# A change to a kernel

A Trainium2 kernel in Tile. Each change is traced through the code before it is run; then its result is given, and at the end why.

## The inputs

From the reference program:

~~~python
kernel_name = 'mk_seq_postln_d1_jaxref_r4_1a40e1'
_drawn_inputs = setup_inputs
def setup_inputs(seed: int=0):
    np.random.seed(seed)
    _w = jnp.asarray
    def _L0_attn_setup():
        import jax, jax.numpy as jnp
        import numpy as np
        import math
        B, N, E, D = (4, 2048, 256, 64)
        key = jax.random.key(seed)
        kx, kq, kk, kv, ko = jax.random.split(key, 5)
        x = jax.random.normal(kx, (B, N, E), dtype=jnp.float32)
        wq = jnp.sign(jax.random.normal(kq, (D, E), dtype=jnp.float32)) / math.sqrt(E)
        wk = jnp.sign(jax.random.normal(kk, (D, E), dtype=jnp.float32)) / math.sqrt(E)
        wv = jnp.sign(jax.random.normal(kv, (D, E), dtype=jnp.float32)) / math.sqrt(E)
        wo = jnp.sign(jax.random.normal(ko, (E, D), dtype=jnp.float32)) / math.sqrt(D)
        return {'x': x, 'wq': wq, 'wk': wk, 'wv': wv, 'wo': wo}
    _L0_attn_in = _L0_attn_setup()
    def _L0_ffn_setup():
        import jax, jax.numpy as jnp
        import numpy as np
        D_IN, D_HID = (256, 1024)
        def _ternary(key, shape):
            return jax.random.randint(key, shape, -1, 2).astype(jnp.float32)
        def _tlin(x, w, s):
            return jnp.einsum('bsi,oi->bso', x, w) * s
        key = jax.random.key(seed)
        ks = jax.random.split(key, 12)
        inv = lambda fan: 1.0 / np.sqrt(fan).astype(np.float32)
        return {'x': jax.random.normal(ks[0], (4, 512, D_IN), dtype=jnp.float32), 'w1_w': _ternary(ks[1], (D_HID, D_IN)), 'w1_s': jax.random.uniform(ks[2], (D_HID,), dtype=jnp.float32) * inv(D_IN), 'w2_w': _ternary(ks[3], (D_HID, D_IN)), 'w2_s': jax.random.uniform(ks[4], (D_HID,), dtype=jnp.float32) * inv(D_IN), 'h1_w': _ternary(ks[5], (D_HID, D_HID)), 'h1_s': jax.random.uniform(ks[6], (D_HID,), dtype=jnp.float32) * inv(D_HID), 'h2_w': _ternary(ks[7], (D_HID, D_HID)), 'h2_s': jax.random.uniform(ks[8], (D_HID,), dtype=jnp.float32) * inv(D_HID), 'w3_w': _ternary(ks[9], (D_IN, D_HID)), 'w3_s': jax.random.uniform(ks[10], (D_IN,), dtype=jnp.float32) * inv(D_HID)}
    _L0_ffn_in = _L0_ffn_setup()
    _d = {'L0_attn_x': _L0_attn_in['x'], 'L0_attn_wq': _L0_attn_in['wq'], 'L0_attn_wk': _L0_attn_in['wk'], 'L0_attn_wv': _L0_attn_in['wv'], 'L0_attn_wo': _L0_attn_in['wo'], 'L0_ffn_w1_w': _L0_ffn_in['w1_w'], 'L0_ffn_w1_s': _L0_ffn_in['w1_s'], 'L0_ffn_w2_w': _L0_ffn_in['w2_w'], 'L0_ffn_w2_s': _L0_ffn_in['w2_s'], 'L0_ffn_h1_w': _L0_ffn_in['h1_w'], 'L0_ffn_h1_s': _L0_ffn_in['h1_s'], 'L0_ffn_h2_w': _L0_ffn_in['h2_w'], 'L0_ffn_h2_s': _L0_ffn_in['h2_s'], 'L0_ffn_w3_w': _L0_ffn_in['w3_w'], 'L0_ffn_w3_s': _L0_ffn_in['w3_s']}
    _x0 = _d['L0_attn_x']
    _d['L0_attn_x'] = jax.random.normal(jax.random.fold_in(jax.random.key(seed), 1), (1, 4096, 256), dtype=_x0.dtype)
    del _x0
    return _d
def setup_inputs(seed=0):
    import zlib
    import numpy as np
    out = dict(_drawn_inputs(seed))
    spreads = {}
    factors = {'L0_ffn_w1_w': 8.0,
     'L0_ffn_w1_s': 8.0,
     'L0_ffn_w2_w': 8.0,
     'L0_ffn_w2_s': 8.0,
     'L0_ffn_h1_w': 8.0,
     'L0_ffn_h1_s': 8.0,
     'L0_ffn_h2_w': 8.0,
     'L0_ffn_h2_s': 8.0,
     'L0_ffn_w3_w': 8.0,
     'L0_ffn_w3_s': 8.0}
    for name, (base, spread) in spreads.items():
        noise = np.random.default_rng([zlib.crc32(name.encode()), seed]).standard_normal(out[name].shape)
        drawn = base * np.exp(spread * noise) if base else spread * noise
        out[name] = jnp.asarray(drawn.astype(out[name].dtype))
    for name, factor in factors.items():
        out[name] = (out[name] * factor).astype(out[name].dtype)
    return out
~~~

## The kernel

This version passes the check below. Parts that the changes do not touch are left out, as marked.

~~~python
import functools
import math
from collections import deque
from contextlib import ExitStack
import concourse.bass as bass
import concourse.tile as tile
from concourse import mybir
from concourse.masks import make_identity
from concourse._compat import with_exitstack
F32 = mybir.dt.float32
FR = mybir.dt.float32r
BF = mybir.dt.bfloat16
I32 = mybir.dt.int32
AF = mybir.ActivationFunctionType
ALU = mybir.AluOpType
AX = mybir.AxisListType
PSUM = bass.MemoryType.PSUM
DRAM = bass.MemoryType.DRAM
P = 128
B = 32
NTOK = 4096
E = 256
D = 64
H = 1024
T = 512
NT = NTOK // T
NP = NT // 2
NS = T // P
KE = E // P
KH = H // P
HK = KH // 2
EPS = 1e-5
WARM = 8
CSCALE = math.sqrt(3.0 / D)
SPREAD = 2.0**5
S1, S2, S3, S4, A11, A12, A22 = range(7)
@with_exitstack
def block_kernel(ctx: ExitStack, tc: tile.TileContext, a: dict, out: bass.AP):
    nc = tc.nc
    cp = ctx.enter_context(tc.tile_pool(name="const", bufs=1))
    def const(name, shape, dt=F32):
        return cp.tile(shape, dt, tag=name, name=name)
    s1 = const("s1", [P, KH])
# ... lines 44 to 51 left out
    row = const("row", [1, P])
    m2hi = const("m2hi", [P, E], FR)
    m2lo = const("m2lo", [P, E], FR)
    flag = const("flag", [1, 1], I32)
    def rstd_of(pool, mv, tag, n=NS):
        r = pool.tile([P, NS], F32, tag=f"r{tag}", name=f"r{tag}")
        nc.vector.tensor_scalar(r[:, :n], mv[:, :n, 1], EPS, None, ALU.add)
        nc.gpsimd.tensor_tensor(r[:, :n], r[:, :n], mhalf[:, :n], ALU.pow)
        return r
    fast = ExitStack()
    fast.enter_context(tc.manual_schedule())
    dp = fast.enter_context(tc.tile_pool(name="dram", bufs=1, space=DRAM))
    bp = fast.enter_context(tc.tile_pool(name="banks", bufs=1, space=PSUM))
    wp = fast.enter_context(tc.tile_pool(name="weights", bufs=1))
    p1 = fast.enter_context(tc.tile_pool(name="one", bufs=1))
    p2 = fast.enter_context(tc.tile_pool(name="two", bufs=2))
    p3 = fast.enter_context(tc.tile_pool(name="three", bufs=3))
    bank = [bp.tile([P, T], F32, tag=f"bank{i}", name=f"bank{i}") for i in range(8)]
# ... lines 70 to 73 left out
    def weight(name, shape):
        return wp.tile(shape, FR, tag=name, name=name)
# ... lines 76 to 81 left out
    fb = [wp.tile([P, HK, T], F32, tag=f"f{i}", name=f"f{i}") for i in range(6)]
    ops = [(weight(f"hi{i}", [P, HK, T]), weight(f"lo{i}", [P, HK, T])) for i in range(3)]
    xT = wp.tile([P, 2, KE, T], F32, tag="xT", name="xT")
    sw = [
        dp.tile([7, 2, P, HK, T // 2], F32, tag=f"sw{i}", name=f"sw{i}") for i in range(2)
    ]
    x2 = {}
    def load_x(t):
        x = p2.tile([P, NS, E], F32, tag="x", name=f"x{t}")
        for g in range(NS // 2):
            c = slice(2 * g, 2 * g + 2)
            nc.sync.dma_start(out=x[:, c, :], in_=a["x"][t][:, c, :])
        return x
    def attention_out(t):
        ps = []
        for g in range(NS // 2):
            po = aux[g].rearrange("p (j e) -> p j e", j=2)
            for j in range(2):
                q = stk[t][:, (2 * g + j) * P : (2 * g + j + 1) * P]
                nc.tensor.matmul(po[:, j, :], q, m2hi, start=True, stop=False)
                nc.tensor.matmul(po[:, j, :], q, m2lo, start=False, stop=True)
            ps.append(po)
        return ps
    def norm_stats(us, mv, s0):
        st = p2.tile([P, 2, 6], F32, tag="bn", name="bn")
        for j, u in enumerate(us):
            nc.vector.bn_stats(st[:, j, :], u)
        for j in range(len(us)):
            nc.vector.bn_aggr(mv[:, s0 + j, :], st[:, j, :])
    def attend_norm(t, x, ps, pool):
        mv = p2.tile([P, NS, 2], F32, tag="mv1", name=f"mv1_{t}")
        y = pool.tile([P, NS, E], F32, tag=f"x2_{t // 2 % 2}", name=f"x2_{t}", bufs=2)
        r = {}
        x2[t] = y
        def add(g, j=slice(0, 2)):
            u = x[:, 2 * g : 2 * g + 2, :][:, j, :]
            nc.vector.tensor_tensor(u, u, ps[g][:, j, :], ALU.add)
        def stats(g):
            norm_stats([x[:, 2 * g + j, :] for j in range(2)], mv, 2 * g)
        def root(g):
            r[g] = rstd_of(p2, mv[:, 2 * g : 2 * g + 2, :], "a", 2)
        def norm(s, engine=nc.vector):
            engine.tensor_scalar(
                y[:, s, :], x[:, s, :], mv[:, s, 0:1],
                r[s // 2][:, s % 2 : s % 2 + 1], ALU.subtract, ALU.mult,
            )
        return add, stats, root, norm
    def turn_on_pe(t, slot):
        hi, lo = slot
        j = t % 2
        def turn(s0, s1):
            for k in range(KE):
                for s in range(s0, s1):
                    nc.tensor.transpose(
                        aux[k][:, s * P : (s + 1) * P], x2[t][:, s, k * P : (k + 1) * P], ident
                    )
        def split(s0, s1):
            c = slice(s0 * P, s1 * P)
            for k in range(KE):
                h = hi[:, 2 * j + k, c]
                nc.scalar.copy(h, aux[k][:, c])
                nc.vector.tensor_tensor(
                    lo[:, 2 * j + k, c], aux[k][:, c], h.bitcast(F32), ALU.subtract
                )
        return turn, split
    moves = deque()
    def move_blocks(t, x):
        n = P // B
        for k in range(KE):
            c = xT[:, t % 2, k, :].rearrange("p (s t) -> p s t", s=NS)
            for i in range(n):
                for q in range(n):
                    moves.append(
                        functools.partial(
                            (nc.sync, nc.gpsimd)[len(moves) % 2].dma_start,
                            out=c[i * B : (i + 1) * B, :, q * B : (q + 1) * B],
                            in_=x[q * B : (q + 1) * B, :, k * P + i * B : k * P + (i + 1) * B],
                        )
                    )
    def move(n):
        for _ in range(min(n, len(moves))):
            moves.popleft()()
    taken = [1]
    def next_slot():
        s = ops[taken[0] % 3]
        taken[0] += 1
        return s
    def convert(src):
        hi, lo = next_slot()
        for h in range(2):
            c = slice(2 * h, 2 * h + 2)
            nc.scalar.copy(hi[:, c, :], src[:, c, :])
            nc.vector.tensor_tensor(
                lo[:, c, :], src[:, c, :], hi[:, c, :].bitcast(F32), ALU.subtract
            )
        return hi, lo
    MOVES = 14
    FILL = {2: 2.0, 3: 4.0, 4: 1.5, 5: 3.5}
    PLACE = {A11: (0, 0), A12: (HK, 0), A22: (HK, T)}
    ORDER = [A11, A12, S2, S1, S3, A22, S4]
    wanted = deque((p, layer, m, h) for p in range(NP) for layer in range(2) for m in ORDER for h in range(2))
    held = deque()
    HELD = 5
    def block(layer, m, h):
        k0, o0 = PLACE[m]
        c = slice(o0 + h * T // 2, o0 + (h + 1) * T // 2)
        return a[f"h{layer + 1}"][:, k0 : k0 + HK, c]
    copies = deque((layer, m, h) for layer in range(2) for m in PLACE for h in range(2))
    products = [0]
    COPY = (*range(8, 14), *range(15, 21))
    def copy():
        layer, m, h = copies.popleft()
        nc.sync.dma_start(out=sw[layer][m, h], in_=block(layer, m, h))
    def fetch():
        while wanted and len(held) < HELD:
            p, layer, m, h = wanted.popleft()
            w = p1.tile([P, HK, T // 2], FR, tag="ws", name=f"ws{m}", bufs=HELD)
            if p == 0 and m in PLACE:
                nc.gpsimd.dma_start(out=w, in_=block(layer, m, h))
            else:
                nc.sync.dma_start(out=w.bitcast(F32), in_=sw[layer][m, h])
            held.append(w)
    def product(ps, part, start):
        for h in range(2):
            w = held.popleft()
            for o in range(2):
                for k in range(HK):
                    for i in range(2):
                        nc.tensor.matmul(
                            ps[2 * h + o], w[:, k, o * P : (o + 1) * P], part[i][:, k, :],
                            start=start and k == 0 and i == 0, stop=k == HK - 1 and i == 1,
                            skip_group_check=True,
                        )
        fetch()
        products[0] += 1
        if products[0] in COPY:
            copy()
        move(MOVES)
    def plus(dst, u, v, op=ALU.add, engine=nc.vector):
        engine.tensor_tensor(dst, u, v, op)
    background = deque()
    owed = [0.0]
    checks_due = [0]
    def fill(us):
        if checks_due[0] > 0:
            checks_due[0] -= 1
            check_job()
            us -= 1.4
        owed[0] = min(owed[0] + us, us)
        while background and owed[0] > 0:
            cost, job = background.popleft()
            owed[0] -= cost
            job()
        if not background:
            owed[0] = 0.0
    def square_layer(xb, first, sc, tail):
        ba, bb, bc, bd, b5, b6 = xb
        def gelu(dst, src, o):
            nc.scalar.activation(dst, src, AF.Gelu, scale=sc[:, o : o + 1])
        def both(h):
            c = slice(2 * h, 2 * h + 2)
            plus(ba[:, c], bb[:, c], ba[:, c], ALU.subtract)
            plus(b5[:, c], bd[:, c], ba[:, c], ALU.subtract)
        def c11(o):
            plus(b6[:, o], b6[:, o], be[o])
            gelu(b6[:, o], b6[:, o], o)
        def c22(o):
            plus(bb[:, o], bb[:, o], be[o])
            gelu(bb[:, o], bb[:, o], HK + o)
        def c12(o):
            plus(ba[:, o], ba[:, o], be[o])
            gelu(ba[:, o], ba[:, o], o)
        both(0)
        product(al, first[0], True)
        tail()
        both(1)
        t2 = convert(b5)
        for h in range(2):
            c = slice(2 * h, 2 * h + 2)
            plus(bb[:, c], bd[:, c], bb[:, c], ALU.subtract)
        for o in range(HK):
            nc.scalar.copy(b6[:, o], al[o])
        product(be, first[1], True)
        t1 = convert(ba)
        for h in range(2):
            c = slice(2 * h, 2 * h + 2)
            plus(bc[:, c], bc[:, c], b5[:, c], ALU.subtract)
        for o in range(HK):
            c11(o)
        product(al, t2, False)
        t3 = convert(bb)
        fill(FILL[2])
        for o in range(HK):
            nc.scalar.copy(ba[:, o], al[o])
        product(be, t1, True)
        t4 = convert(bc)
        fill(FILL[3])
        product(al, t3, False)
        x22 = convert(bd)
        fill(FILL[4])
        for o in range(HK):
            nc.scalar.copy(bb[:, o], al[o])
        for o in range(HK):
            c22(o)
        product(al, t4, False)
        n1 = convert(b6)
        fill(FILL[5])
        for o in range(HK):
            gelu(b5[:, o], al[o], HK + o)
        product(be, x22, False)
        n2 = convert(b5)
        for o in range(3):
            c12(o)
        return (b6, ba, b5, bb, bc, bd), (n1, n2), functools.partial(c12, 3)
    att = ExitStack()
    q1 = att.enter_context(tc.tile_pool(name="att1", bufs=1))
    q2 = att.enter_context(tc.tile_pool(name="att2", bufs=2))
    wkv = q1.tile([P, KE, P], F32, tag="wkv", name="wkv")
    wo = q1.tile([D, E], F32, tag="wo", name="wo")
    es = q1.tile([D, 2, D], F32, tag="es", name="es")
    warm = q1.tile([P, T], BF, tag="warm", name="warm")
    nc.vector.memset(warm, 0.0)
    nc.scalar.dma_start(out=wkv, in_=a["wkv"])
    xt = [fb[t // 2][:, 2 * (t % 2) : 2 * (t % 2) + 2, :] for t in range(NT)]
    last = {}
    for t in range(NT):
        for c in (slice(0, T // 2), slice(T // 2, T)) if t == 0 else (slice(0, T),):
            queue = nc.scalar if t == 1 else nc.sync
            last[t] = queue.dma_start(out=xt[t][:, :, c], in_=a["xt"][t][:, :, c])
    make_identity(nc, ident)
# ... lines 312 to 315 left out
    nc.scalar.dma_start(out=wo, in_=a["wo"])
    def raw_blocks(layer, k, raw, queue=nc.sync):
        w = a[f"h{layer + 1}"]
        for j in range(2):
            d = queue.dma_start(
                out=raw[:, 2 * j : 2 * j + 2, :].rearrange("p b o -> p (b o)"),
                in_=w[:, k + j * HK, :],
            )
        return d
    def sums(layer, k, raw):
        a11, a21, a12, a22 = (raw[:, i, :].bitcast(F32) for i in range(4))
        if layer == 0 and k < 2:
            so = [
                p1.tile([P, HK, T // 2], FR, tag="ws", name=f"so{layer}", bufs=HELD)
# ... lines 330 to 332 left out
        else:
            so = [
                p1.tile([P, 2, T], FR, tag="so", name=f"so{layer}", bufs=2) for _ in range(2)
            ]
        v = [s[:, i, :] for s in so for i in range(2)]
        def store(i):
            nc.gpsimd.dma_start(
                out=sw[layer][2 * i : 2 * i + 2, :, :, k, :].rearrange("m h p o -> p m h o"),
                in_=so[i].bitcast(F32).rearrange("p m (h o) -> p m h o", h=2),
            )
        def first():
            plus(v[0], a21, a22)
            plus(v[1], v[0].bitcast(F32), a11, ALU.subtract)
            store(0)
        def second():
            plus(v[2], a11, a21, ALU.subtract)
            plus(v[3], a12, v[1].bitcast(F32), ALU.subtract)
            store(1)
        return first, second
    xTr = xT.rearrange("p j k t -> p (j k) t")
    raws = fb[4], fb[5], xTr, fb[3]
# ... lines 354 to 359 left out
    def after(name, dst, t):
        tc.add_manual_dep(
            nc.gpsimd.dma_start(out=dst, in_=a[name]).ins, last[t].ins.name,
            mybir.DependencyInfo(mybir.DependencyClass.Sync, mybir.DependencyReason.DATA),
            reason="after what is needed first",
        )
    after("wq", wq, 4)
# ... lines 367 to 374 left out
    def acc():
        turn_of_acc[0] += 1
        return bank[(turn_of_acc[0] - 1) % 6]
    pw = acc()
    for _ in range(WARM):
        nc.tensor.matmul(pw, warm[:, :P], warm, start=True, stop=True)
    pe = aux[0][:, :D]
    xh, xl, kv, pq = {}, {}, {}, {}
    def keys_values(t):
        x = xt[t]
        hi, lo = ops[t % 6 // 2]
        c = slice(2 * (t % 2), 2 * (t % 2) + 2)
        xh[t], xl[t] = hi[:, c, :], lo[:, c, :]
        pk = acc().rearrange("p (s c) -> p s c", s=NS)
        for s in range(NS):
            for k in range(KE):
                nc.tensor.matmul(
                    pk[:, s, :], x[:, k, s * P : (s + 1) * P], wkv[:, k, :],
                    start=(k == 0), stop=(k == KE - 1),
                )
        kv[t] = q2.tile([P, NS, P], F32, tag="kv", name=f"kv{t}")
        nc.scalar.copy(xh[t], x)
        nc.scalar.copy(kv[t], pk)
        nc.vector.tensor_tensor(xl[t], x, xh[t].bitcast(F32), ALU.subtract)
    def energy(t):
        for s in range(NS):
            nc.tensor.matmul(
                pe[:D], kv[t][:, s, :D], kv[t][:, s, D:P],
                start=(t == 0 and s == 0), stop=(t == NT - 1 and s == NS - 1),
            )
    def queries(t, ks=range(KE)):
        if t not in pq:
            pq[t] = acc()
        for k in ks:
            for i, part in enumerate((xh[t], xl[t])):
                nc.tensor.matmul(
                    pq[t], wq[:, k, :], part[:, k, :],
                    start=(k == 0 and i == 0), stop=(k == KE - 1 and i == 1),
                )
    qf = {}
    def stack(t):
        nc.scalar.copy(stk[t], pq[t])
        if t < DIRECT or t >= LATE:
            nc.vector.tensor_tensor(
                stk[t][D:P], pq[t][D:P], stk[t][D:P].bitcast(F32), ALU.subtract
            )
        else:
            qf[t] = q1.tile([P, T], F32, tag="qf", name=f"qf{t}")
            nc.scalar.copy(qf[t][D:P], pq[t][D:P])
    def stack_lo(t):
        nc.gpsimd.tensor_tensor(
            stk[t][D:P], qf[t][D:P], stk[t][D:P].bitcast(F32), ALU.subtract
        )
    EARLY = 2
    DIRECT = 3
    LATE = 6
    for t in range(NT):
        keys_values(t)
        if t > 0:
            energy(t - 1)
        if NT - 1 - EARLY <= t < NT - 1:
            queries(t - NT + 1 + EARLY)
            stack(t - NT + 1 + EARLY)
        if t >= NT - 4:
            if t % 2 == 0:
                early = sums(0, t // 2 - 2, raws[t // 2 - 2])
            early[t % 2]()
    queries(2, (0,))
    energy(NT - 1)
    for j in range(2):
        nc.scalar.mul(es[:, j, :], pe[:D, :], CSCALE)
    queries(2, (1,))
    pm = aux[1][:, :E]
    nc.tensor.matmul(pm, es.rearrange("e c d -> e (c d)"), wo, start=True, stop=True)
    nc.scalar.copy(m2hi, pm)
    nc.vector.tensor_tensor(m2lo, pm, m2hi.bitcast(F32), ALU.subtract)
    stack(2)
    queries(3)
    queries(4)
    po = attention_out(0)
    stack(3)
    stack_lo(3)
    stack(4)
    for t in range(5, NT):
        queries(t)
        if t < LATE:
            stack(t)
    add, stats, root, norm = attend_norm(0, xs[0], po, p2)
    for j in range(2):
        add(0, j)
    stats(0)
    root(0)
    stack_lo(4)
    for j in range(2):
        add(1, j)
    norm(0)
    norm(1)
    stats(1)
    root(1)
    stack_lo(5)
    slot = next_slot()
    turn, split = turn_on_pe(0, slot)
    turn(0, 2)
    split(0, 2)
    norm(2)
    norm(3)
    for t in range(LATE, NT):
        stack(t)
    def gate_products(ps, w, o, slot, j, c=slice(0, T)):
        for k in range(KE):
            for i, part in enumerate(slot):
                nc.tensor.matmul(
                    ps[:, c], w[:, k, o * P : (o + 1) * P], part[:, 2 * j + k, c],
                    start=(k == 0 and i == 0), stop=(k == KE - 1 and i == 1),
                )
    def gate(i, xb):
        j, o = divmod(i, KH)
        pa, pb = ring[i % 3]
        g = xb[2 * (o // HK) + j][:, o % HK]
        nc.scalar.activation(g, pa, AF.Silu, scale=s1[:, o : o + 1])
        nc.vector.scalar_tensor_tensor(g, pb, s2[:, o : o + 1], g, ALU.mult, ALU.mult)
    steps = {}
    xb = (fb[0], fb[1], fb[2], fb[3], fb[4], fb[5])
    for o in range(3):
        for ps, w in zip(ring[o], (w1, w2)):
# ... lines 500 to 507 left out
    late = fast.enter_context(tc.tile_pool(name="late", bufs=2))
    po = attention_out(1)
    add, stats, root, norm = attend_norm(1, xs[1], po, p2)
    raw_blocks(0, 3, raws[3])
    nc.gpsimd.dma_start(out=w3, in_=a["w3"])
    gate(0, xb)
    gate(1, xb)
    add(0)
    gate(2, xb)
    add(1)
    for g in range(2):
        stats(g)
        root(g)
    turn, split = turn_on_pe(1, slot)
    for i in range(3, 2 * KH):
        for ps, w in zip(ring[i % 3], (w1, w2)):
            gate_products(ps, w, i % KH, slot, i // KH)
        gate(i, xb)
        if i == 3:
            for s in range(NS):
# ... lines 528 to 536 left out
        if i == 4:
            first = [convert(xb[0])]
        if i == 8:
            first.append(convert(xb[2]))
        if i in (6, 7, 9, 10):
            if i in (6, 9):
                later = sums(0, i // 3, raws[i // 3])
            later[i % 3]()
        if i == 7:
            raw_blocks(1, 0, xTr, nc.gpsimd)
            xs[2] = load_x(2)
            xs[3] = load_x(3)
        if i == 10:
            fetch()
        if i == 14:
            raw_blocks(1, 1, stacks[:, 0:4, :], nc.gpsimd)
    later_raws = xTr, stacks[:, 0:4, :]
    def second_sums(k):
        both = []
        def begin():
            both.extend(sums(1, k, later_raws[k % 2]))
            both[0]()
        def end():
            both[1]()
            if k + 2 < HK:
                raw_blocks(1, k + 2, later_raws[k % 2], nc.gpsimd)
        return [(1.4, begin), (1.4, end)]
    for _, job in second_sums(0):
        job()
    CH = 1024
    checks = [(a["wq"], wq, KE * P)] + [
        (a[n], w, w.shape[1] * w.shape[2]) for n, w in (("w1", w1), ("w2", w2), ("w3", w3))
    ]
    pieces = [
        (src, w, c, min(CH, n - c)) for src, w, n in checks for c in range(0, n, CH)
    ] + [(a[n], None, c, CH) for n in ("h1", "h2") for c in range(0, KH * H, CH)]
    assert all(n <= CH for *_, n in pieces)
    ND = len(pieces) + 4
    differ = p1.tile([P, ND], F32, tag="differ", name="differ")
    mag = p1.tile([P, 2], F32, tag="mag", name="mag")
    mag3 = p1.tile([P, 2, 2], F32, tag="mag3", name="mag3")
    magr = p1.tile([P, 2, 2], FR, tag="magr", name="magr")
    def stage(i):
        src, w, c, n = pieces[i]
        st = p1.tile([P, CH], F32, tag="so", name="stage", bufs=2)
        nc.gpsimd.dma_start(out=st[:, :n], in_=src.rearrange("p k o -> p (k o)")[:, c : c + n])
        return st
    def compare(i, st):
        src, w, c, n = pieces[i]
        if w is not None:
            nc.vector.scalar_tensor_tensor(
                st[:, :n], st[:, :n], 0.0,
                w.rearrange("p k o -> p (k o)")[:, c : c + n].bitcast(F32),
                ALU.add, ALU.not_equal, accum_out=differ[:, i : i + 1],
            )
            return
        layer = int(src is a["h2"])
        m = mag[:, layer : layer + 1]
        if c == 0:
            nc.vector.tensor_reduce(m, st, AX.X, ALU.max, apply_absolute_value=True)
            nc.vector.tensor_scalar(mag3[:, layer, 0:1], m, 1.0, None, ALU.mult)
            nc.vector.tensor_scalar(mag3[:, layer, 1:2], m, 3.0, None, ALU.mult)
            nc.vector.tensor_copy(magr[:, layer, :], mag3[:, layer, :])
            nc.vector.tensor_tensor(
# ... lines 601 to 608 left out
    mvo = p1.tile([P, NT * NS, 2], F32, tag="mvo", name="mvo")
    def last_products(i, part, s):
        ps = (al, be)[i // 2][s]
        k0 = (0, HK, HK, 0)[i]
        for k in range(HK):
            for q in range(2):
                nc.tensor.matmul(
                    ps[:, :E], part[q][:, k, s * P : (s + 1) * P], w3[:, k0 + k, :],
                    start=i % 2 == 0 and k == 0 and q == 0,
                    stop=i % 2 == 1 and k == HK - 1 and q == 1, skip_group_check=True,
                )
    def take(t, s, engine=nc.gpsimd):
        ps = (al, be)[t % 2][s]
        y = x2[t]
        d = p2.tile([P, E], F32, tag="d", name=f"d{t}", bufs=4)
        nc.vector.tensor_tensor(d, ps[:, :E], s3, ALU.mult)
        engine.tensor_tensor(y[:, s, :], y[:, s, :], d, ALU.add)
# ... lines 626 to 628 left out
        def root(ss):
            norm_stats([y[:, s, :] for s in ss], mvo[:, t * NS : (t + 1) * NS, :], ss[0])
            rs = rstd_of(
                p3, mvo[:, t * NS + ss[0] : t * NS + ss[-1] + 1, :], "o", len(ss)
            )
            r.update({s: rs[:, i : i + 1] for i, s in enumerate(ss)})
        def norm(s, engine=nc.vector):
            engine.tensor_scalar(
                y[:, s, :], y[:, s, :], mvo[:, t * NS + s, 0:1], r[s],
                ALU.subtract, ALU.mult,
            )
        def store(s0, s1, queue=nc.sync):
            queue.dma_start(out=out[t][:, s0:s1, :], in_=y[:, s0:s1, :])
        return root, norm, store
    def end_jobs(t, engine=nc.gpsimd, queue=nc.gpsimd):
        root, norm, store = out_norm(t)
        def half(s):
            root([s, s + 1])
            for i in (s, s + 1):
                norm(i, engine)
            if s:
                store(0, NS, queue)
        return [(1.3, functools.partial(half, s)) for s in (0, 2)]
    def attend_jobs(t):
        add, stats, root, norm = steps[t]
        def half(g):
            stats(g)
            root(g)
            for s in (2 * g, 2 * g + 1):
                norm(s, nc.gpsimd)
        def turn(s):
            for i in (s, s + 1):
                nc.vector.transpose(xs[t][:, i, :], x2[t][:, i, :])
            if s:
                move_blocks(t, xs[t])
        return (
            [(1.3, functools.partial(half, g)) for g in range(2)],
            [(0.8, functools.partial(turn, s)) for s in (0, 2)],
        )
    staged = deque()
    def next_check():
        i = next_check.done
        if len(staged) == 2 or (staged and staged[-1][0] == len(pieces) - 1):
            compare(*staged.popleft())
        if next_check.done < len(pieces):
            staged.append((i, stage(i)))
            next_check.done += 1
    next_check.done = 0
    check_job = next_check
    most = p1.tile([P, 4], F32, tag="most", name="most")
    low, high, fine, some = (most[:, i : i + 1] for i in range(4))
    def bounds(step):
        if step == 0:
            nc.vector.tensor_reduce(some, mvo[:, : (NT - 2) * NS, 1], AX.X, ALU.max)
        if step == 1:
            nc.tensor.transpose(aux[0][:1, :P], some, ident)
            nc.vector.tensor_reduce(most[:1, 3:4], aux[0][:1, :P], AX.X, ALU.max)
        if step == 2:
            nc.tensor.matmul(aux[1][:, :1], row, most[:1, 3:4], start=True, stop=True)
            nc.vector.tensor_scalar(low, aux[1][:, :1], 1.0 / SPREAD, None, ALU.mult)
            nc.vector.tensor_scalar(high, aux[1][:, :1], SPREAD, None, ALU.mult)
    def within(dst, var, so_far):
        nc.vector.tensor_scalar(dst, var, low, so_far, ALU.is_ge, ALU.mult)
        nc.vector.scalar_tensor_tensor(dst, var, high, dst, ALU.is_le, ALU.mult)
    called = [0]
    for p in range(NP):
        ta, tb = 2 * p, 2 * p + 1
        if p > 0:
            first = []
            for i in range(2 * KH):
                for ps, w in zip(ring[i % 3], (w1, w2)):
                    gate_products(ps, w, i % KH, slot, i // KH)
                if i == 0:
                    take(tb - 2, 0)
                    take(tb - 2, 1)
                if i == 1:
                    take(tb - 2, 2)
                    take(tb - 2, 3)
                gate(i, xb)
                if i in (2, 3):
                    fill(1.2)
                if i in (4, 8):
                    first.append(convert(xb[0 if i == 4 else 2]))
                if p + 1 < NP and i in (6, 11):
                    t = ta + 2 + int(i == 11)
                    steps[t] = attend_norm(
                        t, xs[t], attention_out(t), (p2, late)[(p + 1) % 2]
                    )
                    steps[t][0](0)
                    steps[t][0](1)
                if i in (9, 10, 12, 13):
                    fill(1.2)
                if p == NP - 1 and i in (11, 13, 15):
                    bounds((i - 11) // 2)
        if p + 1 < NP:
            (a0, a1), (a2, a3) = attend_jobs(ta + 2)
            (b0, b1), (b2, b3) = attend_jobs(tb + 2)
            if p == 0:
                k1, k2, k3 = (second_sums(k) for k in range(1, HK))
                background.extend((*k1, *k2, a0, *k3, a1, b0, a2, b1, a3, b2, b3))
            else:
                background.extend((a0, a1, b0, b1, a2, a3, b2, b3))
        tail = lambda: None
        for layer, sc in enumerate((hs1, hs2)):
            if p + layer > 0:
                checks_due[0] = min(4 if p else 1, len(pieces) + 2 - called[0])
                called[0] += checks_due[0]
            xb, first, tail = square_layer(xb, first, sc, tail)
        while background:
            background.popleft()[1]()
        if p + 1 < NP:
            nc.scalar.activation(once, mhalf[:, :1], AF.Silu)
        made = {}
        for s in range(NS):
            last_products(0, first[0], s)
        move(MOVES)
        tail()
        made[2] = convert(xb[3])
        for s in range(NS):
            last_products(1, first[1], s)
        move(MOVES)
        made[3] = convert(xb[1])
        for s in range(NS):
            take(ta, s)
        if p == NP - 1:
            break
        for i in (2, 3):
            for s in range(NS):
                last_products(i, made[i], s)
            if i == 2:
                move(len(moves))
                made[4] = convert(xTr)
        if p + 2 < NP:
            xs[ta + 4] = load_x(ta + 4)
            xs[tb + 4] = load_x(tb + 4)
        slot = made[4]
        xb = (xb[4], xb[5], xb[0], xb[2], xb[3], xb[1])
        background.extend(end_jobs(ta))
        background.extend(end_jobs(tb))
    assert next_check.done == len(pieces) and not staged
    def norm_on_act(t, s, minus, r):
        y = x2[t][:, s, :]
        nc.scalar.activation(y, y, AF.Identity, bias=minus, scale=1.0)
        nc.scalar.activation(y, y, AF.Identity, scale=r)
    def close(t, ss):
        mv = mvo[:, t * NS + ss[0] : t * NS + ss[-1] + 1, :]
        norm_stats([x2[t][:, s, :] for s in ss], mvo[:, t * NS : (t + 1) * NS, :], ss[0])
        rs = rstd_of(p3, mv, "o", len(ss))
        nm = p3.tile([P, 2], F32, tag="minus", name="minus")
        nc.vector.tensor_scalar(nm[:, : len(ss)], mv[:, :, 0], -1.0, None, ALU.mult)
        return {s: (nm[:, i : i + 1], rs[:, i : i + 1]) for i, s in enumerate(ss)}
    def store(t, s0, s1):
        nc.sync.dma_start(out=out[t][:, s0:s1, :], in_=x2[t][:, s0:s1, :])
    g, v = nc.gpsimd, nc.vector
    for s in range(NS):
        for i in (2, 3):
            last_products(i, made[i], s)
    ra = close(ta, [0, 1])
    take(tb, 0, g)
    ra.update(close(ta, [2, 3]))
    take(tb, 1, g)
    for s in range(NS):
        norm_on_act(ta, s, *ra[s])
        if s % 2:
            store(ta, s - 1, s + 1)
    ok = p1.tile([P, NT * NS], F32, tag="ok", name="ok")
    n = (NT - 1) * NS
    nc.vector.tensor_reduce(some, differ, AX.X, ALU.add)
    nc.vector.tensor_scalar(fine, some, 0.0, None, ALU.is_le)
    within(ok[:, :n], mvo[:, :n, 1], fine)
    rb = close(tb, [0])
    take(tb, 2, v)
    rb.update(close(tb, [1]))
    for s in range(2):
        norm_on_act(tb, s, *rb[s])
    store(tb, 0, 2)
    take(tb, 3, v)
    rb.update(close(tb, [2]))
    norm_on_act(tb, 2, *rb[2])
    store(tb, 2, 3)
    within(ok[:, n : n + 3], mvo[:, n : n + 3, 1], fine)
    nc.vector.tensor_reduce(some, ok[:, : n + 3], AX.X, ALU.min)
    rb.update(close(tb, [3]))
    within(ok[:, n + 3 :], mvo[:, n + 3 :, 1], some)
    y = x2[tb][:, 3, :]
    nc.vector.tensor_scalar(y, y, mvo[:, n + 3, 0:1], rb[3][1], ALU.subtract, ALU.mult)
    store(tb, 3, 4)
    pf = bank[7][:1, :1]
    nc.tensor.matmul(pf, ok[:, n + 3 :], ones, start=True, stop=True)
    nc.vector.tensor_scalar(flag, pf, float(P), None, ALU.is_lt)
    differs = nc.values_load(
        flag, min_val=0, max_val=1,
        skip_runtime_bounds_check_because="0 or 1: a comparison's result",
    )
    fast.close()
    with tc.If(differs > 0):
        general(tc, a, out, locals())
def general(tc, a, out, c):
    nc = tc.nc
    rstd_of = c["rstd_of"]
    with (
        tc.tile_pool(name="gw", bufs=1) as wp,
        tc.tile_pool(name="gp", bufs=2) as p2,
        tc.tile_pool(name="gacc", bufs=6, space=PSUM) as acc,
        tc.tile_pool(name="gaux", bufs=2, space=PSUM) as aux,
    ):
        def weight(name):
            w = wp.tile(list(a[name].shape), F32, tag=f"g{name}", name=f"g{name}")
            nc.sync.dma_start(out=w, in_=a[name])
            return w
        wq, w1, w2, h1, h2, w3 = (weight(n) for n in ("wq", "w1", "w2", "h1", "h2", "w3"))
        m2 = wp.tile([P, E], F32, tag="gm2", name="gm2")
        nc.vector.tensor_tensor(
            m2, c["m2hi"].bitcast(F32), c["m2lo"].bitcast(F32), ALU.add
        )
        def layer_norm(dst, u):
            mv = p2.tile([P, 1, 2], F32, tag="gmv", name="gmv")
            st = p2.tile([P, 6], F32, tag="gbn", name="gbn")
            nc.vector.bn_stats(st, u)
            nc.vector.bn_aggr(mv[:, 0, :], st)
            r = rstd_of(p2, mv, "g", 1)
            nc.vector.tensor_scalar(
                dst, u, mv[:, 0, 0:1], r[:, 0:1], ALU.subtract, ALU.mult
            )
        def products(w, o, src, nk):
            ps = acc.tile([P, T], F32, tag="acc", name="gps")
            for k in range(nk):
                nc.tensor.matmul(
                    ps, w[:, k, o * P : (o + 1) * P], src[:, k, :],
                    start=(k == 0), stop=(k == nk - 1),
                )
            return ps
        def gelu_layer(src, w, sc):
            h = p2.tile([P, KH, T], F32, tag="gh", name="gh")
            for o in range(KH):
                ps = products(w, o, src, KH)
                nc.scalar.activation(h[:, o, :], ps, AF.Gelu, scale=sc[:, o : o + 1])
            return h
        for t in range(NT):
            xt = p2.tile([P, KE, T], F32, tag="gxt", name="gxt")
            x = p2.tile([P, NS, E], F32, tag="gx", name="gx", bufs=1)
            nc.sync.dma_start(out=xt, in_=a["xt"][t])
            nc.sync.dma_start(out=x, in_=a["x"][t])
            q = p2.tile([D, T], F32, tag="gq", name="gq", bufs=1)
            pq = products(wq, 0, xt, KE)
            nc.scalar.copy(q, pq[:D])
            xT = p2.tile([P, KE, T], F32, tag="gxT", name="gxT", bufs=1)
            for s in range(NS):
                po = aux.tile([P, E], F32, tag="aux", name="gpo")
                nc.tensor.matmul(
                    po, q[:, s * P : (s + 1) * P], m2[:D], start=True, stop=True
                )
                nc.vector.tensor_tensor(x[:, s, :], x[:, s, :], po, ALU.add)
                layer_norm(x[:, s, :], x[:, s, :])
                for k in range(KE):
                    pt = aux.tile([P, P], F32, tag="aux", name="gpt")
                    nc.tensor.transpose(pt, x[:, s, k * P : (k + 1) * P], c["ident"])
                    nc.vector.tensor_copy(xT[:, k, s * P : (s + 1) * P], pt)
            h = p2.tile([P, KH, T], F32, tag="gh", name="gh")
            for o in range(KH):
                pa = products(w1, o, xT, KE)
                pb = products(w2, o, xT, KE)
                g = p2.tile([P, T], F32, tag="gg", name="gg")
# ... lines 892 to 897 left out
            y = p2.tile([P, NS, E], F32, tag="gy", name="gy", bufs=1)
            for s in range(NS):
                ps = acc.tile([P, E], F32, tag="acc", name="gpy")
# ... lines 901 to 909 left out
def _chunks(w):
    o, i = w.shape
    return w.T.reshape(i // P, P, o).transpose(1, 0, 2)
def kernel(**inputs):
# ... lines 914 to 938 left out
    for name, arr in arrays.items():
        arr = np.ascontiguousarray(arr)
        given[f"in_{name}"] = arr
        args[name] = nc.dram_tensor(
            f"in_{name}", arr.shape, mybir.dt.from_np(arr.dtype), kind="ExternalInput"
        ).ap()
    out = nc.dram_tensor("out", (NT, P, NS, E), F32, kind="ExternalOutput").ap()
# ... lines 946 to 951 left out
~~~

## The check

Each version is built for the chip and then run in the instruction-level simulator with its race detector on. The run must end, and the outputs must be finite and agree with the reference within bounds. A version can fail by a data race, a semaphore race, a deadlock, NaN or inf, wrong values, a read of memory that it has not written, or a refusal by the build. The simulator fills memory that was never written with NaN and refuses most reads of bytes that still belong to an earlier tile. Tile gives a tile its slot at its first write; tiles of one tag take their slots in the order in which the code first writes them, while other ready work may be reordered; a deadlock over slots is found when the kernel is built.

## Change 1, to the kernel above

~~~diff
--- before.py
+++ after.py
@@ -30,10 +30,11 @@
 KH = H // P
 HK = KH // 2
 EPS = 1e-5
-WARM = 8
+WARM = 6
 CSCALE = math.sqrt(3.0 / D)
 SPREAD = 2.0**5
 S1, S2, S3, S4, A11, A12, A22 = range(7)
+AGAIN = [getattr(mybir.EngineType, e) for e in ("Activation", "PE", "DVE", "SP")]
 @with_exitstack
 def block_kernel(ctx: ExitStack, tc: tile.TileContext, a: dict, out: bass.AP):
     nc = tc.nc
@@ -177,6 +178,7 @@
         return hi, lo
     MOVES = 14
     FILL = {2: 2.0, 3: 4.0, 4: 1.5, 5: 3.5}
+    FIRST = {2: 2.8, 3: 5.4, 4: 2.8, 5: 5.4}
     PLACE = {A11: (0, 0), A12: (HK, 0), A22: (HK, T)}
     ORDER = [A11, A12, S2, S1, S3, A22, S4]
     wanted = deque((p, layer, m, h) for p in range(NP) for layer in range(2) for m in ORDER for h in range(2))
@@ -192,8 +194,8 @@
     def copy():
         layer, m, h = copies.popleft()
         nc.sync.dma_start(out=sw[layer][m, h], in_=block(layer, m, h))
-    def fetch():
-        while wanted and len(held) < HELD:
+    def fetch(most=HELD):
+        while wanted and len(held) < most:
             p, layer, m, h = wanted.popleft()
             w = p1.tile([P, HK, T // 2], FR, tag="ws", name=f"ws{m}", bufs=HELD)
             if p == 0 and m in PLACE:
@@ -234,7 +236,7 @@
             job()
         if not background:
             owed[0] = 0.0
-    def square_layer(xb, first, sc, tail):
+    def square_layer(xb, first, sc, tail, spare):
         ba, bb, bc, bd, b5, b6 = xb
         def gelu(dst, src, o):
             nc.scalar.activation(dst, src, AF.Gelu, scale=sc[:, o : o + 1])
@@ -270,22 +272,22 @@
             c11(o)
         product(al, t2, False)
         t3 = convert(bb)
-        fill(FILL[2])
+        fill(spare[2])
         for o in range(HK):
             nc.scalar.copy(ba[:, o], al[o])
         product(be, t1, True)
         t4 = convert(bc)
-        fill(FILL[3])
+        fill(spare[3])
         product(al, t3, False)
         x22 = convert(bd)
-        fill(FILL[4])
+        fill(spare[4])
         for o in range(HK):
             nc.scalar.copy(bb[:, o], al[o])
         for o in range(HK):
             c22(o)
         product(al, t4, False)
         n1 = convert(b6)
-        fill(FILL[5])
+        fill(spare[5])
         for o in range(HK):
             gelu(b5[:, o], al[o], HK + o)
         product(be, x22, False)
@@ -301,6 +303,8 @@
     es = q1.tile([D, 2, D], F32, tag="es", name="es")
     warm = q1.tile([P, T], BF, tag="warm", name="warm")
     nc.vector.memset(warm, 0.0)
+    zero = q1.tile([P, P], FR, tag="zero", name="zero")
+    nc.vector.tensor_copy(zero, warm[:, :P])
     nc.scalar.dma_start(out=wkv, in_=a["wkv"])
     xt = [fb[t // 2][:, 2 * (t % 2) : 2 * (t % 2) + 2, :] for t in range(NT)]
     last = {}
@@ -378,6 +382,8 @@
     pw = acc()
     for _ in range(WARM):
         nc.tensor.matmul(pw, warm[:, :P], warm, start=True, stop=True)
+    for _ in range(WARM):
+        nc.tensor.matmul(pw[:, :P], zero, zero, start=True, stop=True)
     pe = aux[0][:, :D]
     xh, xl, kv, pq = {}, {}, {}, {}
     def keys_values(t):
@@ -419,7 +425,9 @@
                 stk[t][D:P], pq[t][D:P], stk[t][D:P].bitcast(F32), ALU.subtract
             )
         else:
-            qf[t] = q1.tile([P, T], F32, tag="qf", name=f"qf{t}")
+            if t % 2 or not qf:
+                two = p1.tile([P, 2, T], F32, tag="so", name=f"qf{t}", bufs=2)
+                qf.update({t + i: two[:, i, :] for i in range(2)})
             nc.scalar.copy(qf[t][D:P], pq[t][D:P])
     def stack_lo(t):
         nc.gpsimd.tensor_tensor(
@@ -450,12 +458,9 @@
     nc.vector.tensor_tensor(m2lo, pm, m2hi.bitcast(F32), ALU.subtract)
     stack(2)
     queries(3)
-    queries(4)
     po = attention_out(0)
     stack(3)
-    stack_lo(3)
-    stack(4)
-    for t in range(5, NT):
+    for t in range(4, NT):
         queries(t)
         if t < LATE:
             stack(t)
@@ -464,20 +469,20 @@
         add(0, j)
     stats(0)
     root(0)
-    stack_lo(4)
     for j in range(2):
         add(1, j)
     norm(0)
     norm(1)
     stats(1)
     root(1)
-    stack_lo(5)
     slot = next_slot()
     turn, split = turn_on_pe(0, slot)
     turn(0, 2)
     split(0, 2)
     norm(2)
     norm(3)
+    for t in range(3, LATE):
+        stack_lo(t)
     for t in range(LATE, NT):
         stack(t)
     def gate_products(ps, w, o, slot, j, c=slice(0, T)):
@@ -546,8 +551,8 @@
             raw_blocks(1, 0, xTr, nc.gpsimd)
             xs[2] = load_x(2)
             xs[3] = load_x(3)
-        if i == 10:
-            fetch()
+        if i in (4, 14):
+            fetch(4 if i == 4 else HELD)
         if i == 14:
             raw_blocks(1, 1, stacks[:, 0:4, :], nc.gpsimd)
     later_raws = xTr, stacks[:, 0:4, :]
@@ -561,8 +566,6 @@
             if k + 2 < HK:
                 raw_blocks(1, k + 2, later_raws[k % 2], nc.gpsimd)
         return [(1.4, begin), (1.4, end)]
-    for _, job in second_sums(0):
-        job()
     CH = 1024
     checks = [(a["wq"], wq, KE * P)] + [
         (a[n], w, w.shape[1] * w.shape[2]) for n, w in (("w1", w1), ("w2", w2), ("w3", w3))
@@ -677,6 +680,7 @@
     check_job = next_check
     most = p1.tile([P, 4], F32, tag="most", name="most")
     low, high, fine, some = (most[:, i : i + 1] for i in range(4))
+    ok = p1.tile([P, NT * NS], F32, tag="ok", name="ok")
     def bounds(step):
         if step == 0:
             nc.vector.tensor_reduce(some, mvo[:, : (NT - 2) * NS, 1], AX.X, ALU.max)
@@ -687,14 +691,25 @@
             nc.tensor.matmul(aux[1][:, :1], row, most[:1, 3:4], start=True, stop=True)
             nc.vector.tensor_scalar(low, aux[1][:, :1], 1.0 / SPREAD, None, ALU.mult)
             nc.vector.tensor_scalar(high, aux[1][:, :1], SPREAD, None, ALU.mult)
+        if step == 3:
+            assert next_check.done == len(pieces) and not staged
+            nc.vector.tensor_reduce(some, differ, AX.X, ALU.add)
+            nc.vector.tensor_scalar(fine, some, 0.0, None, ALU.is_le)
+            n = (NT - 2) * NS
+            within(ok[:, :n], mvo[:, :n, 1], fine)
     def within(dst, var, so_far):
         nc.vector.tensor_scalar(dst, var, low, so_far, ALU.is_ge, ALU.mult)
         nc.vector.scalar_tensor_tensor(dst, var, high, dst, ALU.is_le, ALU.mult)
     called = [0]
+    def ask(n):
+        n = min(n, len(pieces) + 2 - called[0])
+        checks_due[0] += n
+        called[0] += n
     for p in range(NP):
         ta, tb = 2 * p, 2 * p + 1
         if p > 0:
             first = []
+            ask(1)
             for i in range(2 * KH):
                 for ps, w in zip(ring[i % 3], (w1, w2)):
                     gate_products(ps, w, i % KH, slot, i // KH)
@@ -705,7 +720,7 @@
                     take(tb - 2, 2)
                     take(tb - 2, 3)
                 gate(i, xb)
-                if i in (2, 3):
+                if i in (2, 3, 5):
                     fill(1.2)
                 if i in (4, 8):
                     first.append(convert(xb[0 if i == 4 else 2]))
@@ -724,16 +739,19 @@
             (a0, a1), (a2, a3) = attend_jobs(ta + 2)
             (b0, b1), (b2, b3) = attend_jobs(tb + 2)
             if p == 0:
-                k1, k2, k3 = (second_sums(k) for k in range(1, HK))
-                background.extend((*k1, *k2, a0, *k3, a1, b0, a2, b1, a3, b2, b3))
+                k0, k1, k2, k3 = (second_sums(k) for k in range(HK))
+                background.extend((*k0, *k1, a0, a1, *k2, *k3, b0, b1, a2, a3, b2, b3))
             else:
                 background.extend((a0, a1, b0, b1, a2, a3, b2, b3))
         tail = lambda: None
         for layer, sc in enumerate((hs1, hs2)):
             if p + layer > 0:
-                checks_due[0] = min(4 if p else 1, len(pieces) + 2 - called[0])
-                called[0] += checks_due[0]
-            xb, first, tail = square_layer(xb, first, sc, tail)
+                ask(4 if p else 1)
+            if p == NP - 1 and layer == 1:
+                background.append((1.4, functools.partial(bounds, 3)))
+            xb, first, tail = square_layer(
+                xb, first, sc, tail, FILL if p + layer else FIRST
+            )
         while background:
             background.popleft()[1]()
         if p + 1 < NP:
@@ -765,7 +783,6 @@
         xb = (xb[4], xb[5], xb[0], xb[2], xb[3], xb[1])
         background.extend(end_jobs(ta))
         background.extend(end_jobs(tb))
-    assert next_check.done == len(pieces) and not staged
     def norm_on_act(t, s, minus, r):
         y = x2[t][:, s, :]
         nc.scalar.activation(y, y, AF.Identity, bias=minus, scale=1.0)
@@ -780,6 +797,7 @@
     def store(t, s0, s1):
         nc.sync.dma_start(out=out[t][:, s0:s1, :], in_=x2[t][:, s0:s1, :])
     g, v = nc.gpsimd, nc.vector
+    tc.mark_branch_hint_location("again", "LikelyTaken", engines=AGAIN)
     for s in range(NS):
         for i in (2, 3):
             last_products(i, made[i], s)
@@ -791,13 +809,9 @@
         norm_on_act(ta, s, *ra[s])
         if s % 2:
             store(ta, s - 1, s + 1)
-    ok = p1.tile([P, NT * NS], F32, tag="ok", name="ok")
     n = (NT - 1) * NS
-    nc.vector.tensor_reduce(some, differ, AX.X, ALU.add)
-    nc.vector.tensor_scalar(fine, some, 0.0, None, ALU.is_le)
-    within(ok[:, :n], mvo[:, :n, 1], fine)
     rb = close(tb, [0])
-    take(tb, 2, v)
+    take(tb, 2, g)
     rb.update(close(tb, [1]))
     for s in range(2):
         norm_on_act(tb, s, *rb[s])
@@ -806,7 +820,7 @@
     rb.update(close(tb, [2]))
     norm_on_act(tb, 2, *rb[2])
     store(tb, 2, 3)
-    within(ok[:, n : n + 3], mvo[:, n : n + 3, 1], fine)
+    within(ok[:, n - NS : n + 3], mvo[:, n - NS : n + 3, 1], fine)
     nc.vector.tensor_reduce(some, ok[:, : n + 3], AX.X, ALU.min)
     rb.update(close(tb, [3]))
     within(ok[:, n + 3 :], mvo[:, n + 3 :, 1], some)
@@ -817,15 +831,14 @@
     nc.tensor.matmul(pf, ok[:, n + 3 :], ones, start=True, stop=True)
     nc.vector.tensor_scalar(flag, pf, float(P), None, ALU.is_lt)
     differs = nc.values_load(
-        flag, min_val=0, max_val=1,
+        flag, engines=AGAIN, min_val=0, max_val=1,
         skip_runtime_bounds_check_because="0 or 1: a comparison's result",
     )
     fast.close()
-    with tc.If(differs > 0):
+    with tc.If(differs > 0, label="again"):
         general(tc, a, out, locals())
 def general(tc, a, out, c):
     nc = tc.nc
-    rstd_of = c["rstd_of"]
     with (
         tc.tile_pool(name="gw", bufs=1) as wp,
         tc.tile_pool(name="gp", bufs=2) as p2,
@@ -846,7 +859,16 @@
             st = p2.tile([P, 6], F32, tag="gbn", name="gbn")
             nc.vector.bn_stats(st, u)
             nc.vector.bn_aggr(mv[:, 0, :], st)
-            r = rstd_of(p2, mv, "g", 1)
+            var = p2.tile([P, 1], F32, tag="gvar", name="gvar")
+            r = p2.tile([P, 1], F32, tag="gr", name="gr")
+            e = p2.tile([P, 1], F32, tag="ge", name="ge")
+            nc.vector.tensor_scalar(var, mv[:, :, 1], EPS, None, ALU.add)
+            nc.scalar.activation(r, var, AF.Sqrt)
+            nc.vector.reciprocal(r, r)
+            nc.vector.tensor_tensor(e, r, r, ALU.mult)
+            nc.vector.tensor_tensor(e, e, var, ALU.mult)
+            nc.vector.tensor_scalar(e, e, -0.5, 1.5, ALU.mult, ALU.add)
+            nc.vector.tensor_tensor(r, r, e, ALU.mult)
             nc.vector.tensor_scalar(
                 dst, u, mv[:, 0, 0:1], r[:, 0:1], ALU.subtract, ALU.mult
             )
~~~

### Trace

1. Hunks in order.
- `WARM` 8 to 6; `AGAIN` lists Activation, PE, DVE and SP.
- `FIRST` budgets; `fetch(most)`; `square_layer(..., spare)` uses them.
- `zero` FR [P,P] in `q1`; six more matmuls into `pw[:, :P]`.
- `qf` moves from `q1` to pairs in `p1` tag "so" (2 slots); `queries(4)` and the `stack_lo` calls move.
- `fetch` runs at i = 4 (up to 4) and i = 14 (up to 5), tag "ws".
- `second_sums(0)` moves into `background`, whose p = 0 order changes.
- `ok` is allocated earlier; `bounds(3)` is added; `ask` accumulates checks; a fill is added at i = 5.
- Hint, `values_load(engines=AGAIN)` and a labelled `If`; `take(tb, 2, g)`; the `within` range changes; `general` computes rstd by Sqrt, reciprocal and a Newton step.

2. Warm-up. `nc.vector.tensor_copy(zero, warm[:, :P])` follows the memset of `warm`, so `zero` is written before PE reads it. Both matmul operands are FR in SBUF, M = N = 128, output 512 bytes of one bank, `start=True`. Nobody reads `pw`; the bank's later group starts with `start=True`. `q1` loses 2048 bytes and gains 512.

3. t = 3: `t % 2` is 1, new tile, `qf` = {3, 4}. t = 4: even and `qf` is not empty, so half 1 of that tile is used. t = 5: new tile, `qf` = {3, 4, 5, 6}; half 1 is never read. Two tiles, two slots. Each is [P,2,T] fp32 = 4096 bytes, the size of the tag's other tiles. Does `stack_lo` now come too late? `for t in range(3, LATE)` stands before the gates; the printed readers of stk[4] and stk[5] are `attention_out` at p = 1. The next "so" tiles come from `sums(0, 2)` at i = 6 and wait for `stack_lo` on gpsimd, already issued. No cycle. Rows 0 to 63 of `qf` are neither written nor read. `stack_lo` has SBUF operands only, legal for gpsimd.

4. `queries(4)` after `attention_out(0)`. The `acc()` sequence is still 3, 4, 5, 6, 7, so the banks are unchanged; attention uses `aux`.

5. Early fetch. `sums(0,0)` and `sums(0,1)` take four "ws" tiles, all with `store` issued in the loop over t (lines 330 to 332 are not seen). At i = 4 four tiles are fetched: A11 and A12, two halves each, from `block(...)`, an input. The fifth slot is free; the next three wait for stores already ahead on gpsimd. At i = 14 the fifth is S2 h = 0 from `sw[0]`. Its last writer is `later[1]` of `sums(0,3)` at i = 10, earlier in the code. At `product` 1 `held` has 5. This closes.

6. Is `sw[1]` complete before its first read, with k0 deferred? After product n, 2n+5 entries have been fetched. Layer 1's S2 h = 0 is index 18, fetched when 2n+5 reaches 19: product 7, the last of layer 0. All eight jobs of k0..k3 must be issued before it. In layer 0 the fills come after products 3, 4, 5, 6, with no check due.
- fill(2.8): k0, k0, reaching 0.
- fill(5.4): 4.0, 2.6, 1.3, 0: k1, k1, a0, a1.
- fill(2.8): k2, k2, reaching 0.
- fill(5.4): k3, k3, b0, b1.
Rounding could leave a tiny positive remainder and start one job sooner, which charges the next fill exactly its cost; k3 still ends within the last fill. All stores precede product 7. It closes at `FIRST`, with little margin.

7. Raw buffers. k0 reads `xTr`, loaded at i = 7 after `later[1]` has read the old contents. k1 reads `stacks[:, 0:4]`, loaded at i = 14. k0's end loads k2 into `xTr`; k1's end loads k3 into the stacks. `turn` of a3 queues the moves into `xT` only after k3, since a2 follows k3. The stage tiles share tag "so", but the first check is due in layer 1, after all sums.

8. Do the 64 moves still finish? Layer 1, p = 0: fill2 gives 2.0 - 1.4 = 0.6, a2; fill3 gives 3.8: a3, b2, b3. Products 12 to 14 move 42, two `move(MOVES)` 22 more; `move(len(moves))` precedes `convert(xTr)`. Each `turn` follows both halves of its t.

9. Checks. Pieces: 1 + 2 + 2 + 2 + 8 + 8 = 23, so 25 calls. Asked: 1, then 9 at p = 1 (10), 9 at p = 2 (19), at p = 3 1 + 4 (24), and min(4, 1) = 1 (25). Each request meets a fill: seven in the gates, four in each layer. Call 24 compares piece 21, call 25 piece 22, leaving `staged` empty.

10. Gate fills for p > 0, starting from `owed` 0: i = 2 check, -0.2; i = 3 gives 1.0, a job, -0.3; i = 5 gives 0.9, -0.4; i = 9 gives 0.8, -0.5; i = 10 gives 0.7, the fourth job. All four end jobs precede `bounds(0)` at i = 11, which reads mvo of t = 0..5. The takes for tb-2 at i = 0, 1 precede the first job. The x2 slots of t = 0, 1 are thus freed before a0 of p = 1 writes t = 4.
Is `owed` 0 at p = 3? In p = 2: 0.6 a0; 1.9 a1, b0; -0.6; 1.5 b1, a2; about 0.0; then the rest by the 2.6 fill. The queue empties and `owed` resets.

11. `bounds(3)`. It is appended before layer 1 of p = 3, when the background is empty. fill2 runs `check_job()` (call 25) first, then has 0.6 > 0 and runs it: the assertion holds. `low` and `high` come from step 2 at i = 15. `within` covers mvo 0..23, all written. `differ` has 27 columns, 23 from pieces; the four others belong to partly unseen `compare` code, whose calls are all over, and nothing printed writes them later. `fine` is column 2 and survives later writes of `some`, column 3.

12. Tail. n = 28: `ok[:, n - NS : n + 3]` is 24..30. Columns 24..27 come from `close(ta, ...)`, 28..30 from `close(tb, ...)`, all earlier. The minimum covers 0..30, column 31 is last. No hole. `take(tb, 2, g)` reads PSUM on vector; gpsimd only adds SBUF `y` and `d`, then `close(tb, [2])` reads it.

13. Branch without Pool. The register is loaded on four engines. Does `general` need gpsimd? Its `rstd_of` was the one printed user, and it is gone; DMAs are on sync. Lines 892 to 897 and 901 to 909 are not seen. The hint's label "again" matches the `If`. How the builder treats an engine outside the list cannot be read from the code and the Trainium skill does not say; this stays as risk.

14. `general` norm. `mv[:, :, 1]` is [P,1], as `var`. r = 1/sqrt(var), e = 1.5 - 0.5·r²·var, r·e: correct. The Trainium skill's ScalarE page advises against Rsqrt and for a Sqrt with VectorE's reciprocal; here they come in the other order with the same value. All operands are SBUF on vector or scalar.

15. Weighing. No fault was found. The riskiest new access is the read of `sw[1]` S2 in product 7, closed by the `FIRST` budgets, which issue k3 before it. The remaining doubt is the four-engine `If` and its hint. The forecast is a pass.

Verdict before the run: it passes the check (chance of passing: 77 in 100).

### Result

The version passed the check. It also gave the right result on a Trainium2 chip.

## Why change 1 passed

A near version read memory that it had not written, or went out of bounds:

~~~text
RuntimeError: Attempt to read data for sbuf tensor mvo_742 (id: 89) accessed memory that's partially uninitialized
~~~

From that version to this one:

~~~diff
--- before.py
+++ after.py
@@ -721,5 +721,5 @@
                     take(tb - 2, 3)
                 gate(i, xb)
-                if i in (2, 3):
+                if i in (2, 3, 5):
                     fill(1.2)
                 if i in (4, 8):
~~~

The weakest place is the read of `mvo[:, : (NT - 2) * NS, 1]` in `bounds(0)`, issued at i = 11 of p = 3. It takes 24 columns, t = 0..5. The columns of t = 4 and 5 come only from the four end jobs (1.3 each) that the gate fills run.

The change adds `ask(1)`, so the fill at i = 2 spends 1.4 on a check and leaves `owed` at -0.2. With `if i in (2, 3, 5):` the fills at i = 3, 5, 9 and 10 run one job each (`owed` after them -0.3, -0.4, -0.5, then 0 on the empty queue). All four jobs stand before `bounds(0)`.

In the near version the fill at i = 5 is missing. Only i = 3, 9 and 10 run jobs, so `half(2)` of t = 5 is not issued and columns 22 and 23 have no writer. The message says exactly that `mvo` is "partially uninitialized"; it does not name the reader, but the fourth job runs at i = 12, and in the printed code only the `tensor_reduce` in `bounds(0)` reads columns 22 and 23 before that.

The kernel before the change had no `ask(1)` there, so its fills at i = 2, 3, 9 and 10 ran the four jobs. The deciding rule comes from the code, `fill`'s budget arithmetic, and from the check's refusal of unwritten reads.

The trace in hindsight. Step 10 decided it: it counts four end jobs before i = 11, and the near version's message confirms that reader's dependence on the count.

Step 5 is false in "Its last writer is `later[1]` of `sums(0,3)` at i = 10": S2 is index 1, written by `store(0)` in `first`, which is `later[0]` at i = 9. Step 6 is false in "All eight jobs of k0..k3 must be issued before it": S2 needs only each `begin`, so seven jobs in this order. Both conclusions stand.

Step 15 ranks the `sw[1]` read as riskiest; the near run points to `mvo`. Steps 3, 5 and 11 touched left-out lines. The pass settles step 13's doubt that the build accepts the four-engine `If` and its label. Whether any run entered `general` is not shown.

To carry over. When a change makes a budgeted job queue do extra work, recount the budget trip by trip up to each fixed-position reader, and check that every job that writes its bytes has been issued before it.
